# A change to a kernel

A Trainium2 kernel in raw Bass. Each change is traced through the code before it is run; then its result is given, and at the end why.

## The inputs

From the reference program:

~~~python
kernel_name = 'mk_lm_tower_d1_tok_ids1024_r4_59b096'
~~~

The reference program's inputs, by name, type and shape:

~~~text
x: int32 [16, 256]
L0_tok_W: float32 [256, 50257]
L0_attn_w_qkv: float32 [6, 256, 768]
L0_attn_w_out: float32 [6, 256, 256]
L0_attn_b_out: float32 [6, 256]
L0_attn_gamma: float32 [6, 256]
L0_attn_beta: float32 [6, 256]
L0_ffn_gate_w: float32 [256, 8]
L0_ffn_ew1: float32 [8, 256, 512]
L0_ffn_ew2: float32 [8, 256, 512]
L0_ffn_ew3: float32 [8, 512, 256]
L0_ffn_sw1: float32 [256, 512]
L0_ffn_sw2: float32 [256, 512]
L0_ffn_sw3: float32 [512, 256]
~~~

## The kernel

This version passes the check below. Parts that the changes do not touch are left out, as marked.

~~~python
from contextlib import ExitStack
import numpy as np
import concourse.bass as bass
from concourse import mybir
P = 128
def tower(nc, x_ids, tok_w, w_qkv, w_out, b_out, gamma, beta, gate_w, ew1, ew2, ew3, sw1, sw2, sw3, out):
    f32, f16, i32 = mybir.dt.float32, mybir.dt.float16, mybir.dt.int32
    ALU = mybir.AluOpType
    ACT = mybir.ActivationFunctionType
    AX = mybir.AxisListType
    NB, SEQ = x_ids.shape
    D, VOCAB = tok_w.shape
    DEPTH = w_qkv.shape[0]
    E, _, HID = ew1.shape
    TOK = NB * SEQ
    NT = TOK // P
    TB = SEQ // P
    KH = D // P
    HC = HID // P
    NE = E + 1
    ITEMS = DEPTH * NB
    EPS = 1e-5
    TOPK = 2
    SLOT_TILES = (TOK * TOPK + E * (P - 1)) // P + 1
    RING = 4
    assert SLOT_TILES % 2 == 0 and E * P > E * (P - 1)
    WS = 64.0
    KS = 4096.0
    PS = 256.0
    VCH = 512
    VBUF = 4
    VSTEP = VCH * VBUF
    VBLK = VCH // P
    STRETCH = 7
    VROWS = STRETCH * VSTEP
    NSTRETCH = -(-VOCAB // VROWS)
    def first_column(eng, step, j):
        v, last = step * VSTEP + j * VCH, VOCAB - VCH
        return eng.snap(v - (v > last) * (v - last)).with_bounds(min_val=0, max_val=last, guaranteed_mod_val=0, out_of_modulus=1)
    emb_rows = nc.dram_tensor("emb_rows", (VROWS, D), f32, kind="Internal").ap()
    x_rows = nc.dram_tensor("x_rows", (TOK + P, 2 * D), f16, kind="Internal").ap()
    acc_rows = nc.dram_tensor("acc_rows", (TOK + P, D), f32, kind="Internal").ap()
    slot_rows = nc.dram_tensor("slot_rows", (P * SLOT_TILES, 2), i32, kind="Internal").ap()
    h0_rows = nc.dram_tensor("h0_rows", (TOK, D), f32, kind="Internal").ap()
    def wait(eng, sem, value):
        if not (isinstance(value, int) and value <= 0):
            eng.wait_ge(sem, value)
    ctx = ExitStack()
    with ctx:
        def sb(name, shape, dt, where=ctx):
            return where.enter_context(nc.sbuf_tensor(name, shape, dt))
        def sem(name):
            return ctx.enter_context(nc.semaphore(name))
        X = sb("X", [P, NT, D], f32)
# ... lines 55 to 60 left out
        before = sb("before", [P, P], f16)
# ... lines 62 to 69 left out
        pb = [ctx.enter_context(nc.psum_tensor(f"bank{i}", [P, 512], f32)) for i in range(8)]
# ... lines 71 to 80 left out
        s_h0st = [sem(f"s_h0st{i}") for i in range(4)]
        s_reuse, s_passed = sem("s_reuse"), sem("s_passed")
        s_id, s_idmax, s_wstage, s_gap = sem("s_id"), sem("s_idmax"), sem("s_wstage"), sem("s_gap")
        s_st, s_stat, s_var, s_rstd, s_norm = sem("s_st"), sem("s_stat"), sem("s_var"), sem("s_rstd"), sem("s_norm")
        NG4 = NT // 4
        emb = ExitStack()
        VW = [sb(f"VW{i}", [P, KH, VCH], f32, emb) for i in range(VBUF)]
        VR = [sb(f"VR{i}", [P, VBLK, D], f32, emb) for i in range(VBUF)]
        FST = [sb(f"FST{i}", [P, KH * 2 * HID + HC * D], f32, emb) for i in range(2)]
# ... lines 90 to 94 left out
        WQKV = KH * 3 * D
        WL = WQKV + KH * D
        Wst = sb("Wst", [P, WL], f32, att)
        WSL = NB // 2
        WSN = WL // WSL
        Wsc = sb("Wsc", [P, WSN], f32, att)
        Wn = sb("Wn", [P, 2, WL], f16, att)
        Wc = sb("Wc", [P, 2, WL], f16, att)
        rows = sb("rows", [P, 2, 3, D], f32, att)
# ... lines 104 to 106 left out
        hf = sb("hf", [P, TB, D], f32, att)
        hhl = sb("hhl", [P, 2, TB, D], f16, att)
        hT = sb("hT", [P, 2, KH, SEQ], f16, att)
        EQ = sb("EQ", [P, KH, SEQ], f32, att)
        EQhl = sb("EQhl", [P, 2, KH, SEQ], f16, att)
        eqT = sb("eqT", [P, 2, TB, D], f16, att)
        EK = sb("EK", [P, TB, D], f32, att)
        khl = sb("khl", [P, 2, TB, D], f16, att)
        vT = sb("vT", [P, 2, KH, SEQ], f16, att)
        MT = sb("MT", [P, 2, KH, D], f16, att)
        PR = sb("PR", [P, 2, KH, D], f16, att)
# ... lines 118 to 120 left out
        s_rows = sem("s_rows")
        s_wsc, s_wnhi, s_wnlo = sem("s_wsc"), sem("s_wnhi"), sem("s_wnlo")
        s_wq, s_wk, s_wv, s_wo = sem("s_wq"), sem("s_wk"), sem("s_wv"), sem("s_wo")
        s_astat, s_amv, s_avar, s_arstd, s_xn = (sem(n) for n in ("s_astat", "s_amv", "s_avar", "s_arstd", "s_xn"))
        s_hg, s_hb, s_hhi, s_h, s_xb = (sem(n) for n in ("s_hg", "s_hb", "s_hhi", "s_h", "s_xb"))
        s_th, s_hT = sem("s_th"), sem("s_hT")
        s_q, s_qmax, s_nqmax, s_eq, s_eqhi, s_eqlo, s_tq, s_eqT, s_rzq = (
            sem(n) for n in ("s_q", "s_qmax", "s_nqmax", "s_eq", "s_eqhi", "s_eqlo", "s_tq", "s_eqT", "s_rzq"))
        s_k, s_kmax, s_nkmax, s_ek, s_rzk, s_rzks, s_khi, s_klo = (
            sem(n) for n in ("s_k", "s_kmax", "s_nkmax", "s_ek", "s_rzk", "s_rzks", "s_khi", "s_klo"))
        s_v, s_vhi, s_vlo = sem("s_v"), sem("s_vhi"), sem("s_vlo")
        s_m, s_mhi, s_mlo = sem("s_m"), sem("s_mhi"), sem("s_mlo")
        s_p, s_phi, s_plo = sem("s_p"), sem("s_phi"), sem("s_plo")
        s_o, s_x = sem("s_o"), sem("s_x")
        b_h, b_q, b_k, b_v, b_e, b_m, b_p, b_o = pb
        hT_ps = b_h[:, :].bitcast(f16).rearrange("p (a k n) -> p a k n", a=2, k=KH)
        eqT_ps = b_e[:, :].bitcast(f16).rearrange("p (a k n) -> p a k n", a=2, k=TB)
        q_ps = b_q[:, :].rearrange("p (k n) -> p k n", k=KH)
# ... lines 139 to 201 left out
        def stretches(eng):
            eng.wait_ge(s_idmax, 1)
            return eng.snap(eng.value_load(idmax[0:1, 0:1], min_val=0, max_val=VOCAB - 1) // VROWS + 1)
        def steps(eng):
            return eng.snap(stretches(eng) * STRETCH)
        def layer(u):
            return u // NB
        def seq(u):
            return u % NB
        def tiles(u):
            return X[:, bass.ds(seq(u) * TB, TB), :]
        def wview(w, part, j, k, c0, n):
            at = k * 3 * D + j * D + c0 if j < 3 else WQKV + k * D + c0
            return w[:, part, at:at + n]
        PARTS = [(0, 0), (0, 1), (1, 0)]
        def item_loop(eng, one, lead, prepare=False):
            for t in range(-lead, 1):
                one(t, prepare and t == 0)
            if not prepare:
                with eng.Fori(1, ITEMS - lead) as t:
                    one(t, False)
            else:
                with eng.Fori(1, NB // 2) as t:
                    one(t, True)
                with eng.Fori(NB // 2, NB) as t:
                    one(t, False)
                with eng.Fori(1, DEPTH - 1) as l:
                    with eng.Fori(0, NB // 2) as b:
                        one(eng.snap(l * NB + b), True)
                    with eng.Fori(NB // 2, NB) as b:
                        one(eng.snap(l * NB + b), False)
                with eng.Fori(ITEMS - NB, ITEMS - lead) as t:
                    one(t, False)
            for t in range(ITEMS - lead, ITEMS):
                one(t, False)
        EARLY = 2
        def have(u):
            return not isinstance(u, int) or 0 <= u < ITEMS
        @block.sync
        def _(sp):
# ... lines 242 to 244 left out
            def load_expert(e):
                if e >= 2:
                    sp.wait_ge(s_flo, e - 1)
                w1, w2, w3 = (ew1[e], ew2[e], ew3[e]) if e < E else (sw1, sw2, sw3)
                st = FST[e % 2]
                st12 = st[:, 0:FW12].rearrange("p (k w n) -> p k w n", k=KH, w=2)
                sp.dma_start(st12[:, :, 0, :], w1.rearrange("(k p) n -> p k n", p=P)).then_inc(s_fstage[e % 2], 16)
                sp.dma_start(st12[:, :, 1, :], w2.rearrange("(k p) n -> p k n", p=P)).then_inc(s_fstage[e % 2], 16)
                sp.dma_start(st[:, FW12:].rearrange("p (c n) -> p c n", c=HC),
                             w3.rearrange("(c p) n -> p c n", p=P)).then_inc(s_fstage[e % 2], 16)
# ... lines 255 to 257 left out
            def load(step, v0, j):
                if not isinstance(step, int):
                    sp.wait_ge(s_wtr[j], step)
                sp.dma_start(VW[j][:, :, :], src[:, :, bass.ds(v0, VCH)]).then_inc(s_wload[j], 16)
            for j in range(VBUF):
                load(0, j * VCH, j)
# ... lines 264 to 276 left out
            for l in range(DEPTH):
                if l:
                    sp.wait_ge(s_wsc, WSL * l)
                sp.dma_start(Wst[:, 0:WQKV].rearrange("p (k n) -> p k n", k=KH),
                             w_qkv[l].rearrange("(k p) n -> p k n", p=P)).then_inc(s_wstage, 16)
# ... lines 282 to 285 left out
                for r, v in enumerate((gamma, beta, b_out)):
                    sp.dma_start(rows[:, l % 2, r, :], v[l:l + 1, :].broadcast_to([P, D])).then_inc(s_rows, 16)
                sp.wait_ge(s_wnlo, WSL * (l + 1))
                for j, (used, ready) in enumerate(((s_q, s_wq), (s_k, s_wk), (s_v, s_wv), (s_p, s_wo))):
                    if l:
                        sp.wait_ge(used, NB * l)
# ... lines 292 to 295 left out
                    for a in range(2):
                        sp.dma_start(part(Wc, a), part(Wn, a)).then_inc(ready, 16)
            def load_h0(g):
                if g >= 2:
                    sp.wait_ge(s_h1, g - 1)
                sp.dma_start(h0b[:, g % 2, :, :], h0_rows.rearrange("(t p) d -> p t d", p=P)[:, 4 * g:4 * g + 4, :])\
                  .then_inc(s_h0ld[g % 2], 16)
# ... lines 303 to 315 left out
                             xhl[:, g % 2, :, :, :].rearrange("p t a d -> p t (a d)")).then_inc(s_xst[g % 2], 16)
            sp.wait_ge(s_scat, 16 * TOPK * NT)
            sp.dma_start(slots[:, :, :].rearrange("p t c -> p (t c)"), slot_rows.rearrange("(p t) c -> p (t c)", p=P)).then_inc(s_slots, 16)
            for g in range(NG4):
                sp.wait_ge(s_acc, 4 * (g + 1))
                sp.dma_start(acc_rows[g * 4 * P:(g + 1) * 4 * P, :].rearrange("(t p) d -> p t d", p=P),
                             X[:, 4 * g:4 * g + 4, :]).then_inc(s_accinit, 16)
            sp.wait_ge(s_sadd, 16 * SLOT_TILES)
            flat = out.rearrange("b s d -> (b s) d")
            for g in range(4):
                at = slice(g * TOK // 4, (g + 1) * TOK // 4)
                sp.dma_start(flat[at, :], acc_rows[at, :]).then_inc(s_out, 16)
            sp.wait_ge(s_out, 64)
        @block.gpsimd
        def _(pool):
            pool.memset(ident[:, :], 0.0).then_inc(s_id, 1)
            pool.memset(mhalf[:, :], -0.5)
            pool.wait_ge(s_id, 1)
            pool.affine_select(out=ident[:, :], in_=ident[:, :], compare_op=ALU.not_equal, fill=1.0, base=0,
                               pattern=[[-1, P]], channel_multiplier=1).then_inc(s_id, 1)
            pool.wait_ge(s_id, 2)
            pool.tensor_copy(ident16[:, :], ident[:, :])
            pool.memset(ones16[:, :], 1.0).then_inc(s_id, 1)
            pool.wait_ge(s_id, 3)
            pool.affine_select(out=before[:, :], in_=ones16[:, :], compare_op=ALU.is_gt, fill=0.0, base=0,
                               pattern=[[1, P]], channel_multiplier=-1).then_inc(s_const, 1)
            pool.memset(epst[:, :], EPS)
            pool.wait_ge(s_ids, 16)
            pool.sem_inc(s_reuse, 1)
            with pool.Fori(0, stretches(pool)) as q:
                for j in range(VBUF):
                    pool.wait_ge(s_wst[j], (q + 1) * (STRETCH * 16))
                pool.sem_inc(s_passed, 1)
                for t in range(NT):
                    pool.indirect_dma_start(out=X[:, t, :], out_offset=None, in_=emb_rows,
                                            in_offset=bass.IndirectOffsetOnAxis(ap=idx[:, t:t + 1], axis=0),
                                            bounds_check=VROWS - 1, oob_is_err=False)\
                        .then_inc(s_gath[t // 8], 16)
                for g in range(4):
                    pool.wait_ge(s_gath[g], (q + 1) * 128)
                pool.sem_inc(s_passed, 1)
                pool.tensor_scalar(idx[:, :], idx[:, :], -VROWS, None, ALU.add).then_inc(s_reuse, 1)
                pool.wait_ge(s_reuse, q + 2)
                pool.sem_inc(s_passed, 1)
            for g in range(4):
                pool.wait_ge(s_stat, 8 * (g + 1))
                v = mv[:, 8 * g:8 * g + 8, 1]
                pool.tensor_scalar(v, v, EPS, None, ALU.add).then_inc(s_var, 1)
                pool.wait_ge(s_var, g + 1)
                pool.tensor_tensor(rstd[:, 8 * g:8 * g + 8], v, mhalf[:, 0:8], ALU.pow).then_inc(s_rstd, 1)
            def cut(n):
                lo = bass.ds((n % WSL) * WSN, WSN)
                pool.wait_ge(s_wnhi, n + 1)
                pool.sem_inc(s_passed, 1)
                pool.tensor_tensor(Wn[:, 1, lo], Wsc[:, :], Wn[:, 0, lo], ALU.subtract).then_inc(s_wnlo, 1)
            for n in range(WSL):
                cut(n)
            def one(t, prep):
                u = t + 3
                if have(u):
                    pool.wait_ge(s_amv, u + 1)
                    pool.tensor_tensor(avar[:, :], amv[:, :, 1], epst[:, :], ALU.add).then_inc(s_avar, 1)
                    pool.wait_ge(s_avar, u + 1)
                    wait(pool, s_xn, u)
                    pool.tensor_tensor(arstd[:, :], avar[:, :], mhalf[:, 0:TB], ALU.pow).then_inc(s_arstd, 1)
                    pool.wait_ge(s_rows, 48 * (layer(u) + 1))
                    pool.wait_ge(s_xn, u + 1)
                    pool.sem_inc(s_passed, 1)
                    row = lambda r: rows[:, bass.ds(layer(u) % 2, 1), r, :].broadcast_to([P, TB, D])
                    pool.tensor_tensor(xn[:, :, :], xn[:, :, :], row(0), ALU.mult).then_inc(s_hg, 1)
                    pool.wait_ge(s_hg, u + 1)
                    wait(pool, s_th, u)
                    pool.sem_inc(s_passed, 1)
                    pool.tensor_tensor(hf[:, :, :], xn[:, :, :], row(1), ALU.add)
                    pool.tensor_tensor(hhl[:, 0, :, :], xn[:, :, :], row(1), ALU.add).then_inc(s_hhi, 1)
                    pool.wait_ge(s_hhi, u + 1)
                    pool.tensor_tensor(hhl[:, 1, :, :], hf[:, :, :], hhl[:, 0, :, :], ALU.subtract).then_inc(s_h, 1)
                    pool.tensor_tensor(tiles(u), tiles(u), row(2), ALU.add).then_inc(s_xb, 1)
                if prep:
                    cut(t + WSL if isinstance(t, int) else pool.snap(WSL * (layer(t) + 1) + t % WSL))
            item_loop(pool, one, 3, prepare=True)
            pool.wait_ge(s_x, NB + ITEMS)
            pool.iota(iota8[:, :], pattern=[[1, E]], base=0, channel_multiplier=0)
            pool.iota(iota_t[:, :], pattern=[[1, SLOT_TILES]], base=0, channel_multiplier=0)
            for c in range(TOPK):
                pool.iota(pay[:, c, :, 0], pattern=[[P, NT]], base=0, channel_multiplier=1)
            pool.iota(blank[:, :, 0], pattern=[[0, SLOT_TILES]], base=TOK, channel_multiplier=1)
            pool.memset(blank[:, :, 1], 0)
            pool.memset(zrow[:, :], 0.0).then_inc(s_ffnc, 1)
            def low(g):
                pool.wait_ge(s_fxhi, g + 1)
                pool.tensor_tensor(xhl[:, g % 2, :, 1, :], xf[:, g % 2, :, :], xhl[:, g % 2, :, 0, :], ALU.subtract).then_inc(s_fxlo, 1)
            for g in range(NG4):
                pool.wait_ge(s_stat, NT + 4 * (g + 1))
                v = mv[:, 4 * g:4 * g + 4, 1]
                pool.tensor_scalar(v, v, EPS, None, ALU.add).then_inc(s_var, 1)
                pool.wait_ge(s_var, 4 + g + 1)
                pool.tensor_tensor(rstd[:, 4 * g:4 * g + 4], v, mhalf[:, 0:4], ALU.pow).then_inc(s_rstd, 1)
                if g:
                    low(g - 1)
            low(NG4 - 1)
            pool.wait_ge(s_pay, 1)
            pool.wait_ge(s_blank, 16)
            for c in range(TOPK):
                for t in range(NT):
                    pool.indirect_dma_start(out=slot_rows, out_offset=bass.IndirectOffsetOnAxis(ap=sloti[:, 2, c, t:t + 1], axis=0),
                                            in_=pay[:, c, t, :], in_offset=None).then_inc(s_scat, 16)
            pool.wait_ge(s_slots, 16)
# ... lines 424 to 426 left out
            def gather(j):
                if j >= RING:
                    pool.wait_ge(s_tx, j - RING + 1)
                pool.indirect_dma_start(out=xg[j % RING], out_offset=None, in_=x_rows,
                                        in_offset=bass.IndirectOffsetOnAxis(ap=slots[:, j, 0:1], axis=0)).then_inc(s_xg[j % RING], 16)
            pool.wait_ge(s_texp, 1)
            for j in range(RING - 1):
                gather(j)
            for j in range(SLOT_TILES):
# ... lines 436 to 440 left out
                else:
                    pool.wait_ge(s_sadd, 16 * j)
                pool.indirect_dma_start(out=acc_rows, out_offset=bass.IndirectOffsetOnAxis(ap=slots[:, j, 0:1], axis=0),
                                        in_=yout[:, j % 2, :], in_offset=None, compute_op=ALU.add).then_inc(s_sadd, 16)
        @block.tensor
        def _(pe):
# ... lines 447 to 449 left out
            def chunk(step, j):
                pe.wait_ge(s_wload[j], (step + 1) * 16)
                if not (isinstance(step, int) and step == 0):
                    pe.wait_ge(s_wcp[j], step * 2)
                for v in range(VBLK):
                    for k in range(KH):
                        last = nc.tensor.transpose(pb[2 * j + v // 2][:, (v % 2) * D + k * P:(v % 2) * D + k * P + P],
                                                   VW[j][:, k, v * P:(v + 1) * P], ident[:, :])
                last.then_inc(s_wtr[j], 1)
            for j in range(VBUF):
                chunk(0, j)
            with pe.Fori(1, n) as step:
                for j in range(VBUF):
                    chunk(step, j)
            for j in range(VBUF):
                pe.wait_ge(s_wcp[j], n * 2)
            def product(dst, m, lhs, rhs, sem_):
                for o in range(m):
                    last = None
                    for i, (a, b) in enumerate(PARTS):
                        for k in range(2):
                            last = mm(dst[:, o, :], lhs(a, k, o), rhs(b, k), start=(i == 0 and k == 0), stop=(i == 2 and k == 1))
                last.then_inc(sem_, 1)
            def flip(dst, src, sem_):
                for a in range(2):
                    for k in range(2):
                        for t in range(2):
                            last = nc.tensor.transpose(dst[:, a, k, t * P:(t + 1) * P], src[:, a, t, k * P:(k + 1) * P], ident16[:, :])
                last.then_inc(sem_, 1)
            blk = lambda o: slice(o * P, (o + 1) * P)
            def one(t, prep):
                u = t + 1
                if have(u):
                    pe.wait_ge(s_hT, u + 1)
                    pe.wait_ge(s_wq, 32 * (layer(u) + 1))
                    wait(pe, s_eqhi, u)
                    product(q_ps, KH, lambda a, k, o: wview(Wc, a, 0, k, o * P, P), lambda b, k: hT[:, b, k, :], s_q)
                if have(t):
                    pe.wait_ge(s_eqT, t + 1)
                    pe.wait_ge(s_klo, t + 1)
                    wait(pe, s_mlo, t)
                    product(m_ps, KH, lambda a, k, o: eqT[:, a, k, blk(o)], lambda b, k: khl[:, b, k, :], s_m)
                if have(u):
                    pe.wait_ge(s_wk, 32 * (layer(u) + 1))
                    wait(pe, s_ek, u)
                    product(k_ps, TB, lambda a, k, o: hT[:, a, k, blk(o)], lambda b, k: wview(Wc, b, 1, k, 0, D), s_k)
                if have(t):
                    pe.wait_ge(s_mlo, t + 1)
                    pe.wait_ge(s_wo, 32 * (layer(t) + 1))
                    wait(pe, s_plo, t)
                    product(p_ps, KH, lambda a, k, o: MT[:, a, k, blk(o)], lambda b, k: wview(Wc, b, 3, k, 0, D), s_p)
                if have(u):
                    pe.wait_ge(s_wv, 32 * (layer(u) + 1))
                    wait(pe, s_vlo, u)
                    product(v_ps, KH, lambda a, k, o: wview(Wc, a, 2, k, o * P, P), lambda b, k: hT[:, b, k, :], s_v)
                if have(t + 2):
                    pe.wait_ge(s_h, t + 3)
                    wait(pe, s_hT, t + 2)
                    flip(hT_ps, hhl, s_th)
                if have(u):
                    pe.wait_ge(s_eqlo, u + 1)
                    wait(pe, s_eqT, u)
                    flip(eqT_ps, EQhl, s_tq)
                if have(t):
                    pe.wait_ge(s_plo, t + 1)
                    pe.wait_ge(s_vlo, t + 1)
                    wait(pe, s_x, t + NB)
                    product(o_ps, TB, lambda a, k, o: vT[:, a, k, blk(o)], lambda b, k: PR[:, b, k, :], s_o)
            item_loop(pe, one, 2)
            pe.wait_ge(s_x, NB + ITEMS)
            pe.wait_ge(s_gwlo, 1)
            def turn(g):
                pe.wait_ge(s_fxlo, g + 1)
                if g >= 2:
                    pe.wait_ge(s_xT, 2 * (g - 1))
                for a in range(2):
                    dst = pb[2 * (g % 2) + a][:, :].bitcast(f16).rearrange("p (k n) -> p k n", k=KH)
                    for k in range(KH):
                        for t in range(4):
                            last = nc.tensor.transpose(dst[:, k, t * P:(t + 1) * P], xhl[:, g % 2, t, a, k * P:(k + 1) * P], ident16[:, :])
                last.then_inc(s_fT, 1)
            def route(g):
                pe.wait_ge(s_xT, 2 * (g + 1))
                if g >= 2:
                    pe.wait_ge(s_gcp, g - 1)
                for t in range(4):
                    for i, (a, b) in enumerate(PARTS):
                        for k in range(KH):
                            last = mm(pb[4 + g % 2][:, t * E:(t + 1) * E], xT[:, a, k, (4 * g + t) * P:(4 * g + t + 1) * P],
                                      gwp[:, b, k, :], start=(i == 0 and k == 0), stop=(i == 2 and k == 1))
                last.then_inc(s_gate, 1)
            for g in range(NG4):
                turn(g)
                if g:
                    route(g - 1)
            route(NG4 - 1)
            pe.wait_ge(s_gcp, NG4)
            def ranks():
                pe.wait_ge(s_mask, 1)
                m = mask[:, :, :].rearrange("p t e -> p (t e)")
                mm(pb[6][:, 0:NT * E], before[:, :], m, start=True, stop=True)
                mm(pb[7][:, 0:NT * E], ones16[:, :], m, start=True, stop=True).then_inc(s_rank, 1)
            def cols(w, e, k, c0, n):
                if isinstance(e, int):
                    return w[:, e, k, c0:c0 + n]
                return w[:, :, :, :].rearrange("p e k n -> p (e k n)")[:, bass.ds(e + (k * w.shape[3] + c0), n)]
            def up(i, p, e, src):
                if not (isinstance(i, int) and i < 2):
                    pe.wait_ge(s_g, i - 1)
                for w in range(2):
                    for c in range(HC):
                        n_ = 0
                        for a, b in PARTS:
                            for k in range(KH):
                                last = mm(pb[2 * p + w][:, c * P:(c + 1) * P], cols((W12h, W12l)[a], e, k, w * HID + c * P, P),
                                          src(b, k), start=(n_ == 0), stop=(n_ == 5))
                                n_ += 1
                last.then_inc(s_h12, 1)
            def down(i, p, e):
                pe.wait_ge(s_glo, i + 1)
                if not isinstance(e, int) and not (isinstance(i, int) and i < NT + 2):
                    pe.wait_ge(s_yout, i - NT - 1)
                elif not (isinstance(i, int) and i < 2):
                    pe.wait_ge(s_acc, i - 1)
                n_ = 0
                for a, b in PARTS:
                    for c in range(HC):
                        last = mm(pb[4 + p][:, 0:D], gThl[:, p, a, c, :], cols((W3h, W3l)[b], e, c, 0, D), start=(n_ == 0), stop=(n_ == 11))
                        n_ += 1
                last.then_inc(s_y, 1)
            def up_shared(i, p):
                up(i, p, E, lambda b, k: xT[:, b, k, bass.ds(i * P, P)])
            up_shared(0, 0)
            up_shared(1, 1)
# ... lines 584 to 592 left out
            def which(j):
                e = pe.value_load(texp[0:1, bass.ds(j, 1)], min_val=0, max_val=E - 1)
                return pe.snap(e * (KH * 2 * HID)), pe.snap(e * (HC * D))
            def turn_slots(j, b, nth):
                p = b % 2
                pe.wait_ge(s_xg[b], 16 * nth)
                if not (isinstance(j, int) and j < 2):
                    pe.wait_ge(s_txcp, j - 1)
                dst = pb[6 + p][:, 0:D].bitcast(f16).rearrange("p (a k n) -> p a k n", a=2, k=KH)
                for a in range(2):
                    for k in range(KH):
                        last = nc.tensor.transpose(dst[:, a, k, :], xg[b][:, a * D + k * P:a * D + (k + 1) * P], ident16[:, :])
                last.then_inc(s_tx, 1)
            def up_slots(j, p, e):
                pe.wait_ge(s_txcp, j + 1)
                up(j + NT, p, e, lambda b, k: xTg[:, p, b, k, :])
# ... lines 609 to 634 left out
        def _(act):
            A = nc.scalar.activation
            def expert_high(e):
                act.wait_ge(s_fstage[e % 2], 48 * (e // 2 + 1))
                A(W12h[:, e, :, :].rearrange("p k n -> p (k n)"), FST[e % 2][:, 0:FW12], ACT.Copy, scale=WS)
                A(W3h[:, e, :, :].rearrange("p k n -> p (k n)"), FST[e % 2][:, FW12:], ACT.Copy, scale=WS).then_inc(s_fhi, 1)
# ... lines 641 to 643 left out
            def chunk(step, v0, j):
                act.wait_ge(s_wtr[j], step + 1)
                if not (isinstance(step, int) and step == 0):
                    act.wait_ge(s_wst[j], step * 16)
                A(VR[j][:, 0:2, :].rearrange("p a b -> p (a b)"), pb[2 * j][:, :], ACT.Copy).then_inc(s_wcp[j], 1)
                act.wait_ge(s_wcp[j], (step + 1) * 2)
                act.wait_ge(s_reuse, step // STRETCH + 1)
                act.dma_start(emb_rows[bass.ds(v0, VCH), :].rearrange("(v p) d -> p v d", p=P), VR[j][:, :, :]).then_inc(s_wst[j], 16)
            for j in range(VBUF):
                chunk(0, j * VCH, j)
# ... lines 654 to 657 left out
            for e in range(EARLY, NE):
                expert_high(e)
            def cut(n, l, s):
                at = bass.ds(s * WSN, WSN)
                act.wait_ge(s_wstage, 32 * (l + 1))
                wait(act, s_wnlo, n)
                A(Wsc[:, :], Wst[:, at], ACT.Copy, scale=WS).then_inc(s_wsc, 1)
                act.wait_ge(s_wsc, n + 1)
                if not (isinstance(l, int) and l == 0):
                    act.wait_ge(s_wo, 32 * l)
                A(Wn[:, 0, at], Wsc[:, :], ACT.Copy).then_inc(s_wnhi, 1)
            for n_ in range(WSL):
                cut(n_, 0, n_)
            def one(t, prep):
                u = t + 1
                if have(t):
                    act.wait_ge(s_v, t + 1)
                    wait(act, s_o, t)
                    A(vT[:, 0, :, :], v_ps, ACT.Copy, scale=1.0 / WS).then_inc(s_vhi, 1)
                if have(t):
                    act.wait_ge(s_m, t + 1)
                    act.wait_ge(s_rzq, t + 1)
                    wait(act, s_p, t)
                    for k in range(KH):
                        last = A(MT[:, 0, k, :], m_ps[:, k, :], ACT.Copy, scale=rzq[:, k:k + 1])
                    last.then_inc(s_mhi, 1)
                if have(u):
                    act.wait_ge(s_nqmax, u + 1)
                    wait(act, s_eqlo, u)
                    wait(act, s_rzq, u)
                    for k in range(KH):
                        last = A(EQ[:, k, :], q_ps[:, k, :], ACT.Exp, bias=nqmax[:, k:k + 1], scale=1.0 / WS, accum_out=zq[:, k:k + 1])
                    last.then_inc(s_eq, 1)
                    wait(act, s_tq, u)
                    for k in range(KH):
                        last = A(EQhl[:, 0, k, :], q_ps[:, k, :], ACT.Exp, bias=nqmax[:, k:k + 1], scale=1.0 / WS)
                    last.then_inc(s_eqhi, 1)
                    act.wait_ge(s_nkmax, u + 1)
                    wait(act, s_klo, u)
                    for k in range(TB):
                        last = A(EK[:, k, :], k_ps[:, k, :], ACT.Exp, bias=nkmax[:, k:k + 1], scale=1.0 / WS, accum_out=zk[:, k:k + 1])
                    last.then_inc(s_ek, 1)
                if have(t):
                    act.wait_ge(s_p, t + 1)
                    wait(act, s_o, t)
                    A(PR[:, 0, :, :], p_ps, ACT.Copy, scale=PS / (KS * WS)).then_inc(s_phi, 1)
                if have(u):
                    act.wait_ge(s_rzks, u + 1)
                    wait(act, s_m, u)
                    for k in range(TB):
                        last = A(khl[:, 0, k, :], EK[:, k, :], ACT.Copy, scale=rzks[:, k:k + 1])
                    last.then_inc(s_khi, 1)
                if have(t + 2):
                    act.wait_ge(s_th, t + 3)
                    A(hT[:, :, :, :], hT_ps, ACT.Copy).then_inc(s_hT, 1)
                if have(u):
                    act.wait_ge(s_tq, u + 1)
                    A(eqT[:, :, :, :], eqT_ps, ACT.Copy).then_inc(s_eqT, 1)
                if prep:
                    l = layer(t) + 1
                    cut(t + WSL if isinstance(t, int) else act.snap(WSL * l + t % WSL), l, t % WSL)
            item_loop(act, one, 2, prepare=True)
            act.wait_ge(s_gw, 16)
            A(gwp[:, 0, :, :], gw[:, :, :], ACT.Copy).then_inc(s_gwhi, 1)
            def turned(g):
                act.wait_ge(s_fT, g + 1)
                for a in range(2):
                    A(xT[:, a, :, g * 4 * P:(g + 1) * 4 * P],
                      pb[2 * (g % 2) + a][:, :].bitcast(f16).rearrange("p (k n) -> p k n", k=KH), ACT.Copy).then_inc(s_xT, 1)
            for g in range(NG4):
                act.wait_ge(s_xf, g + 1)
                if g >= 2:
                    act.wait_ge(s_fT, g - 1)
                    act.wait_ge(s_xst[g % 2], 16 * (g // 2))
                A(xhl[:, g % 2, :, 0, :], xf[:, g % 2, :, :], ACT.Copy).then_inc(s_fxhi, 1)
                if g:
                    turned(g - 1)
            turned(NG4 - 1)
            act.wait_ge(s_gap, 1)
            A(gexp[:, :], gap[:, :], ACT.Exp).then_inc(s_gexp, 1)
            for w in range(2):
                act.wait_ge(s_xst[w], 16 * NG4 // 2)
            def gate(i, p, between=None):
                act.wait_ge(s_h12, i + 1)
                if not (isinstance(i, int) and i < 2):
                    act.wait_ge(s_g, i - 1)
                A(silu[:, p, :, :], pb[2 * p][:, :].rearrange("p (c n) -> p c n", c=HC), ACT.Silu, scale=1.0 / WS).then_inc(s_silu, 1)
                if between:
                    between()
                act.wait_ge(s_g, i + 1)
                if not (isinstance(i, int) and i < 2):
                    act.wait_ge(s_y, i - 1)
                A(gThl[:, p, 0, :, :], gT32[:, p, :, :], ACT.Copy).then_inc(s_ghi, 1)
            gate(0, 0)
            gate(1, 1)
            with act.Fori(1, NT // 2) as h:
                i = act.snap(h * 2)
                gate(i, 0)
                gate(act.snap(i + 1), 1)
            def turned_slots(j, p):
                act.wait_ge(s_tx, j + 1)
                A(xTg[:, p, :, :, :], pb[6 + p][:, 0:D].bitcast(f16).rearrange("p (a k n) -> p a k n", a=2, k=KH), ACT.Copy)\
                    .then_inc(s_txcp, 1)
            turned_slots(0, 0)
            with act.Fori(0, SLOT_TILES // 2 - 1) as h:
                j = act.snap(h * 2)
                gate(j + NT, 0, lambda: turned_slots(j + 1, 1))
                gate(j + NT + 1, 1, lambda: turned_slots(j + 2, 0))
            gate(SLOT_TILES - 2 + NT, 0, lambda: turned_slots(SLOT_TILES - 1, 1))
            gate(SLOT_TILES - 1 + NT, 1)
        @block.vector
        def _(dve):
            V = nc.vector
            dve.wait_ge(s_idrow, 16)
            V.tensor_reduce(idmax[:, 0:1], idrow[:, :], AX.X, ALU.max).then_inc(s_idmax, 1)
            dve.wait_ge(s_idmax, 1)
            def expert_low(e):
                dve.wait_ge(s_fstage[e % 2], 48 * (e // 2 + 1))
                dve.wait_ge(s_fhi, e + 1)
                V.scalar_tensor_tensor(W12l[:, e, :, :].rearrange("p k n -> p (k n)"), FST[e % 2][:, 0:FW12], WS,
                                       W12h[:, e, :, :].rearrange("p k n -> p (k n)"), ALU.mult, ALU.subtract)
                V.scalar_tensor_tensor(W3l[:, e, :, :].rearrange("p k n -> p (k n)"), FST[e % 2][:, FW12:], WS,
                                       W3h[:, e, :, :].rearrange("p k n -> p (k n)"), ALU.mult, ALU.subtract).then_inc(s_flo, 1)
            for e in range(EARLY):
                expert_low(e)
            n = steps(dve)
            def chunk(step, j):
                dve.wait_ge(s_wtr[j], step + 1)
                if not (isinstance(step, int) and step == 0):
                    dve.wait_ge(s_wst[j], step * 16)
                V.tensor_copy(VR[j][:, 2:4, :].rearrange("p a b -> p (a b)"), pb[2 * j + 1][:, :]).then_inc(s_wcp[j], 1)
            for j in range(VBUF):
                chunk(0, j)
            with dve.Fori(1, n) as step:
                for j in range(VBUF):
                    chunk(step, j)
            for e in range(EARLY, NE):
                expert_low(e)
            for g in range(4):
                dve.wait_ge(s_gath[g], (n // STRETCH) * 128)
                for t in range(8 * g, 8 * g + 8):
                    V.bn_stats(stats[:, t % 8, :], X[:, t, :]).then_inc(s_st, 1)
                dve.wait_ge(s_st, 8 * (g + 1))
                for t in range(8 * g, 8 * g + 8):
                    V.bn_aggr(mv[:, t, :], stats[:, t % 8:t % 8 + 1, :]).then_inc(s_stat, 1)
                dve.wait_ge(s_h0st[g], 16)
                dve.wait_ge(s_rstd, g + 1)
                for t in range(8 * g, 8 * g + 8):
                    last = V.tensor_scalar(X[:, t, :], X[:, t, :], mv[:, t, 0:1], rstd[:, t:t + 1], ALU.subtract, ALU.mult)
                    if t % TB == TB - 1:
                        last.then_inc(s_x, 1)
            def norm(u):
                dve.wait_ge(s_arstd, u + 1)
                wait(dve, s_hhi, u)
                for k in range(TB):
                    last = V.tensor_scalar(xn[:, k, :], X[:, bass.ds(seq(u) * TB + k, 1), :].rearrange("p a n -> p (a n)"),
                                           amv[:, k, 0:1], arstd[:, k:k + 1], ALU.subtract, ALU.mult)
                last.then_inc(s_xn, 1)
            def add(t):
                dve.wait_ge(s_o, t + 1)
                dve.wait_ge(s_xb, t + 1)
                V.scalar_tensor_tensor(tiles(t), o_ps, 1.0 / PS, tiles(t), ALU.mult, ALU.add).then_inc(s_x, 1)
            def one(t, prep):
                u, w = t + 1, t + 3
                if have(t - 1):
                    add(t - 1)
                if have(t):
                    dve.wait_ge(s_vhi, t + 1)
                    V.scalar_tensor_tensor(vT[:, 1, :, :], v_ps, 1.0 / WS, vT[:, 0, :, :], ALU.mult, ALU.subtract).then_inc(s_vlo, 1)
                if have(u):
                    dve.wait_ge(s_q, u + 1)
                    V.tensor_reduce(qmax[:, :], q_ps, AX.X, ALU.max).then_inc(s_qmax, 1)
                    dve.wait_ge(s_qmax, u + 1)
                    wait(dve, s_eqhi, u)
                    V.tensor_scalar(nqmax[:, :], qmax[:, :], -1.0 / WS, None, ALU.mult).then_inc(s_nqmax, 1)
                if have(w):
                    dve.wait_ge(s_x, w + 1)
                    for k in range(TB):
                        V.bn_stats(stats[:, k, :], X[:, bass.ds(seq(w) * TB + k, 1), :].rearrange("p a n -> p (a n)")).then_inc(s_astat, 1)
                if have(t):
                    dve.wait_ge(s_mhi, t + 1)
                    if have(w):
                        dve.wait_ge(s_astat, (w + 1) * TB)
                        wait(dve, s_avar, w)
                    for k in range(KH):
                        last = V.scalar_tensor_tensor(MT[:, 1, k, :], m_ps[:, k, :], rzq[:, k:k + 1], MT[:, 0, k, :], ALU.mult, ALU.subtract)
                    last.then_inc(s_mlo, 1)
                if have(w):
                    if not have(t):
                        dve.wait_ge(s_astat, (w + 1) * TB)
                        wait(dve, s_avar, w)
                    for k in range(TB):
                        last = V.bn_aggr(amv[:, k, :], stats[:, k:k + 1, :])
                    last.then_inc(s_amv, 1)
                if have(u):
                    dve.wait_ge(s_k, u + 1)
                    V.tensor_reduce(kmax[:, :], k_ps, AX.X, ALU.max).then_inc(s_kmax, 1)
                    dve.wait_ge(s_kmax, u + 1)
                    V.tensor_scalar(nkmax[:, :], kmax[:, :], -1.0 / WS, None, ALU.mult).then_inc(s_nkmax, 1)
                    dve.wait_ge(s_eqhi, u + 1)
                    V.reciprocal(rzq[:, :], zq[:, :]).then_inc(s_rzq, 1)
                    V.tensor_tensor(EQhl[:, 1, :, :], EQ[:, :, :], EQhl[:, 0, :, :], ALU.subtract).then_inc(s_eqlo, 1)
                    dve.wait_ge(s_ek, u + 1)
                    V.reciprocal(rzk[:, :], zk[:, :]).then_inc(s_rzk, 1)
                    dve.wait_ge(s_rzk, u + 1)
                    V.tensor_scalar(rzks[:, :], rzk[:, :], KS, None, ALU.mult).then_inc(s_rzks, 1)
                if have(t):
                    dve.wait_ge(s_phi, t + 1)
                    V.scalar_tensor_tensor(PR[:, 1, :, :], p_ps, PS / (KS * WS), PR[:, 0, :, :], ALU.mult, ALU.subtract).then_inc(s_plo, 1)
                if have(u):
                    dve.wait_ge(s_rzks, u + 1)
                    dve.wait_ge(s_khi, u + 1)
                    for k in range(TB):
                        last = V.scalar_tensor_tensor(khl[:, 1, k, :], EK[:, k, :], rzks[:, k:k + 1], khl[:, 0, k, :], ALU.mult, ALU.subtract)
                    last.then_inc(s_klo, 1)
                if have(w):
                    norm(w)
            item_loop(dve, one, 3)
            add(ITEMS - 1)
            dve.wait_ge(s_x, NB + ITEMS)
            def gates_out(g):
                dve.wait_ge(s_gate, g + 1)
                V.tensor_copy(gates[:, 4 * g:4 * g + 4, :], pb[4 + g % 2][:, 0:4 * E].rearrange("p (t e) -> p t e", t=4)).then_inc(s_gcp, 1)
            dve.wait_ge(s_gwhi, 1)
            V.tensor_tensor(gwp[:, 1, :, :], gw[:, :, :], gwp[:, 0, :, :], ALU.subtract).then_inc(s_gwlo, 1)
            def add_h0(g):
                x4 = X[:, 4 * g:4 * g + 4, :]
                dve.wait_ge(s_h0ld[g % 2], 16 * (g // 2 + 1))
                V.tensor_tensor(x4, x4, h0b[:, g % 2, :, :], ALU.add).then_inc(s_h1, 1)
                dve.wait_ge(s_h1, g + 1)
                half = 4 * (g % 2)
                for t in range(4):
                    V.bn_stats(stats[:, half + t, :], X[:, 4 * g + t, :]).then_inc(s_st, 1)
                dve.wait_ge(s_st, NT + 4 * (g + 1))
                for t in range(4):
                    V.bn_aggr(mv[:, 4 * g + t, :], stats[:, half + t:half + t + 1, :]).then_inc(s_stat, 1)
            add_h0(0)
            for g in range(NG4):
                if g + 1 < NG4:
                    add_h0(g + 1)
                dve.wait_ge(s_rstd, 4 + g + 1)
                if g >= 2:
                    dve.wait_ge(s_fxlo, g - 1)
                for t in range(4):
                    last = V.tensor_scalar(xf[:, g % 2, t, :], X[:, 4 * g + t, :], mv[:, 4 * g + t, 0:1], rstd[:, 4 * g + t:4 * g + t + 1],
                                           ALU.subtract, ALU.mult)
                last.then_inc(s_xf, 1)
                if g >= 2:
                    gates_out(g - 2)
            gates_out(NG4 - 2)
            gates_out(NG4 - 1)
            count = [0]
            def link(ins):
                count[0] += 1
                ins.then_inc(s_route, 1)
                dve.wait_ge(s_route, count[0])
            dve.wait_ge(s_gcp, NG4)
            for w in range(2):
                dve.wait_ge(s_xst[w], 16 * NG4 // 2)
            for t in range(NT):
                last = V.max(top8[:, t, :], gates[:, t, :])
            link(last)
            for t in range(NT):
# ... lines 921 to 924 left out
            link(V.tensor_copy(iota8f[:, :], iota8[:, :]))
            V.tensor_tensor(gap[:, :], top8[:, :, 1], top8[:, :, 0], ALU.subtract).then_inc(s_gap, 1)
            dve.wait_ge(s_gexp, 1)
            link(V.tensor_scalar(gden[:, :], gexp[:, :], 1.0, None, ALU.add))
# ... lines 929 to 936 left out
            def gated(i, p):
                dve.wait_ge(s_silu, i + 1)
                if not (isinstance(i, int) and i < 2):
                    dve.wait_ge(s_ghi, i - 1)
                V.scalar_tensor_tensor(gT32[:, p, :, :], pb[2 * p + 1][:, :].rearrange("p (c n) -> p c n", c=HC), 1.0 / WS,
                                       silu[:, p, :, :], ALU.mult, ALU.mult).then_inc(s_g, 1)
            def glow(i, p):
                dve.wait_ge(s_ghi, i + 1)
                V.tensor_tensor(gThl[:, p, 1, :, :], gT32[:, p, :, :], gThl[:, p, 0, :, :], ALU.subtract).then_inc(s_glo, 1)
            def share(i, p):
                dve.wait_ge(s_y, i + 1)
                x = X[:, bass.ds(i, 1), :].rearrange("p a n -> p (a n)")
                V.scalar_tensor_tensor(x, pb[4 + p][:, 0:D], 1.0 / WS, x, ALU.mult, ALU.add).then_inc(s_acc, 1)
            for i in range(2):
# ... lines 951 to 969 left out
            while step < E:
                V.tensor_copy(ends[:, 1 - at, 0:step], ends[:, at, 0:step])
                link(V.tensor_tensor(ends[:, 1 - at, step:], ends[:, at, step:], ends[:, at, 0:E - step], ALU.add))
                at, step = 1 - at, 2 * step
            link(V.tensor_tensor(ends[:, 2, :], ends[:, at, :], ends[:, 4, :], ALU.subtract))
            link(V.tensor_scalar(ends[:, 3, :], ends[:, 2, :], float(P), None, ALU.mult))
            link(V.tensor_tensor(scan[:, 1 - src, :, :], scan[:, src, :, :], totals[:, :, :], ALU.subtract))
            link(V.tensor_tensor(place[:, :, :], place[:, :, :], scan[:, 1 - src, :, :], ALU.add))
            link(V.tensor_tensor(place[:, :, :], place[:, :, :], ends[:, 3:4, :].broadcast_to(shape), ALU.add))
# ... lines 979 to 1002 left out
            def weigh(j, p):
                dve.wait_ge(s_y, j + NT + 1)
                if not (isinstance(j, int) and j < 2):
                    dve.wait_ge(s_sadd, (j - 1) * 16)
                w = slots[:, bass.ds(j, 1), 1:2].bitcast(f32).rearrange("p a n -> p (a n)")
                V.tensor_scalar(yout[:, p, :], pb[4 + p][:, 0:D], w, None, ALU.mult).then_inc(s_yout, 1)
            def pair(j, first=False):
                gated(j + NT, 0)
                if not first:
                    weigh(j - 1, 1)
                glow(j + NT, 0)
                gated(j + NT + 1, 1)
                weigh(j, 0)
                glow(j + NT + 1, 1)
# ... lines 1017 to 1021 left out
_INS = ["x", "L0_tok_W", "L0_attn_w_qkv", "L0_attn_w_out", "L0_attn_b_out", "L0_attn_gamma", "L0_attn_beta",
        "L0_ffn_gate_w", "L0_ffn_ew1", "L0_ffn_ew2", "L0_ffn_ew3", "L0_ffn_sw1", "L0_ffn_sw2", "L0_ffn_sw3"]
def kernel(**inputs):
# ... lines 1025 to 1028 left out
    for name in _INS:
        a = np.ascontiguousarray(inputs[name])
        arrays[f"in_{name}"] = a
        args.append(nc.dram_tensor(f"in_{name}", a.shape, mybir.dt.from_np(a.dtype), kind="ExternalInput").ap())
    shape = (*inputs["x"].shape, inputs["L0_tok_W"].shape[0])
    args.append(nc.dram_tensor("out_rows", shape, mybir.dt.float32, kind="ExternalOutput").ap())
# ... lines 1035 to 1037 left out
~~~

## The check

Each version is built for the chip and then run in the instruction-level simulator with its race detector on. The run must end, and the outputs must be finite and agree with the reference within bounds. A version can fail by a data race, a semaphore race, a deadlock, NaN or inf, wrong values, a read of memory that it has not written, or a refusal by the build. The simulator fills memory that was never written with NaN and refuses most reads of bytes that still belong to an earlier tile.

## Change 1, to the kernel above

~~~diff
--- before.py
+++ after.py
@@ -357,19 +357,19 @@
                 pool.tensor_scalar(idx[:, :], idx[:, :], -VROWS, None, ALU.add).then_inc(s_reuse, 1)
                 pool.wait_ge(s_reuse, q + 2)
                 pool.sem_inc(s_passed, 1)
+            def cut(n):
+                lo = bass.ds((n % WSL) * WSN, WSN)
+                pool.wait_ge(s_wnhi, n + 1)
+                pool.sem_inc(s_passed, 1)
+                pool.tensor_tensor(Wn[:, 1, lo], Wsc[:, :], Wn[:, 0, lo], ALU.subtract).then_inc(s_wnlo, 1)
             for g in range(4):
                 pool.wait_ge(s_stat, 8 * (g + 1))
                 v = mv[:, 8 * g:8 * g + 8, 1]
                 pool.tensor_scalar(v, v, EPS, None, ALU.add).then_inc(s_var, 1)
                 pool.wait_ge(s_var, g + 1)
                 pool.tensor_tensor(rstd[:, 8 * g:8 * g + 8], v, mhalf[:, 0:8], ALU.pow).then_inc(s_rstd, 1)
-            def cut(n):
-                lo = bass.ds((n % WSL) * WSN, WSN)
-                pool.wait_ge(s_wnhi, n + 1)
-                pool.sem_inc(s_passed, 1)
-                pool.tensor_tensor(Wn[:, 1, lo], Wsc[:, :], Wn[:, 0, lo], ALU.subtract).then_inc(s_wnlo, 1)
-            for n in range(WSL):
-                cut(n)
+                for n in range(WSL * max(g - 1, 0) // 3, WSL * g // 3):
+                    cut(n)
             def one(t, prep):
                 u = t + 3
                 if have(u):
@@ -493,6 +493,10 @@
                     pe.wait_ge(s_wk, 32 * (layer(u) + 1))
                     wait(pe, s_ek, u)
                     product(k_ps, TB, lambda a, k, o: hT[:, a, k, blk(o)], lambda b, k: wview(Wc, b, 1, k, 0, D), s_k)
+                if have(t + 2):
+                    pe.wait_ge(s_h, t + 3)
+                    wait(pe, s_hT, t + 2)
+                    flip(hT_ps, hhl, s_th)
                 if have(t):
                     pe.wait_ge(s_mlo, t + 1)
                     pe.wait_ge(s_wo, 32 * (layer(t) + 1))
@@ -502,10 +506,6 @@
                     pe.wait_ge(s_wv, 32 * (layer(u) + 1))
                     wait(pe, s_vlo, u)
                     product(v_ps, KH, lambda a, k, o: wview(Wc, a, 2, k, o * P, P), lambda b, k: hT[:, b, k, :], s_v)
-                if have(t + 2):
-                    pe.wait_ge(s_h, t + 3)
-                    wait(pe, s_hT, t + 2)
-                    flip(hT_ps, hhl, s_th)
                 if have(u):
                     pe.wait_ge(s_eqlo, u + 1)
                     wait(pe, s_eqT, u)
@@ -793,13 +793,19 @@
                     chunk(step, j)
             for e in range(EARLY, NE):
                 expert_low(e)
-            for g in range(4):
+            def first_stats(g):
                 dve.wait_ge(s_gath[g], (n // STRETCH) * 128)
+                if g:
+                    dve.wait_ge(s_stat, 8 * g)
                 for t in range(8 * g, 8 * g + 8):
                     V.bn_stats(stats[:, t % 8, :], X[:, t, :]).then_inc(s_st, 1)
                 dve.wait_ge(s_st, 8 * (g + 1))
                 for t in range(8 * g, 8 * g + 8):
                     V.bn_aggr(mv[:, t, :], stats[:, t % 8:t % 8 + 1, :]).then_inc(s_stat, 1)
+            first_stats(0)
+            for g in range(4):
+                if g < 3:
+                    first_stats(g + 1)
                 dve.wait_ge(s_h0st[g], 16)
                 dve.wait_ge(s_rstd, g + 1)
                 for t in range(8 * g, 8 * g + 8):
@@ -861,6 +867,8 @@
                     V.reciprocal(rzk[:, :], zk[:, :]).then_inc(s_rzk, 1)
                     dve.wait_ge(s_rzk, u + 1)
                     V.tensor_scalar(rzks[:, :], rzk[:, :], KS, None, ALU.mult).then_inc(s_rzks, 1)
+                if have(w):
+                    norm(w)
                 if have(t):
                     dve.wait_ge(s_phi, t + 1)
                     V.scalar_tensor_tensor(PR[:, 1, :, :], p_ps, PS / (KS * WS), PR[:, 0, :, :], ALU.mult, ALU.subtract).then_inc(s_plo, 1)
@@ -870,8 +878,6 @@
                     for k in range(TB):
                         last = V.scalar_tensor_tensor(khl[:, 1, k, :], EK[:, k, :], rzks[:, k:k + 1], khl[:, 0, k, :], ALU.mult, ALU.subtract)
                     last.then_inc(s_klo, 1)
-                if have(w):
-                    norm(w)
             item_loop(dve, one, 3)
             add(ITEMS - 1)
             dve.wait_ge(s_x, NB + ITEMS)
~~~

### Trace

1. Hunks in order.
 - Pool: `cut` is defined earlier, and its WSL calls are spread over the g loop. Touches Wn, Wsc, s_wnhi, s_wnlo, mv, rstd.
 - PE: `flip(hT_ps, hhl, s_th)` for item t+2 moves from after the v product to before the p and v products. Touches b_h, hhl, s_h, s_hT, s_th and, through ACT, hT.
 - DVE: the start-up statistics run one group ahead as `first_stats`, with a new wait on s_stat. Touches stats, mv, X.
 - DVE: `norm(w)` moves before the PR and khl low parts. Touches xn, arstd, amv, s_xn.

2. Pool ranges. `flip` walks two t blocks and SEQ = TB*P, so TB = 2. The gathers use 4 groups of 8, so NT = 32, NB = 16, WSL = 8. g=0 gives range(0,0); g=1 gives range(0,2); g=2 gives range(2,5); g=3 gives range(5,8). The cuts are 0..7, each once and in order.

3. Can Pool now block on ACT in a cycle? At g=1, cut(0) waits `s_wnhi, 1`. ACT's first cut needs s_wstage 32 and its own earlier expert_high calls. Those depend on s_fstage and on s_flo, which DVE finishes before first_stats(0). ACT cut(1) waits s_wnlo 1, which Pool's cut(0) gives. Nothing printed in that chain needs rstd of group 2. SP's lines before staging are partly left out, so any wait there is unseen; the printed lines show no cycle.

4. Does the early cut overwrite live emb memory? Pool has already waited on `s_wst[j]` for every stretch, and s_stat 16 follows all of DVE's expert_low. s_wnhi follows ACT's FST reads. The write of Wn part 1 is behind those readers.

5. DVE start-up. first_stats(1) writes stats slots 0..7, which group 0's bn_aggr reads. `dve.wait_ge(s_stat, 8 * g)` asks for 8, the eight completed aggregations; g=3 asks for 24. Pool's in-place variance add covers mv of group g, while bn_aggr writes group g+1, so the bytes are disjoint. Trip g=0: stats 1, then rstd 1, normalise 0. Trip g=2: stats 3, then rstd 3. Trip g=3: only normalise. Pool needs s_stat 24 after its cuts 0 and 1, and DVE reaches that after rstd 1. No cycle there.

6. Moved norm. norm(w) waits s_arstd w+1 and s_hhi w. For t=-1, w=2: hhi of item 1 needs s_th 1, which is flip(0), issued by PE in trip -2. In general s_hhi w = t+3 needs flip(t+1), in PE trip t-1. xn is still protected by s_hhi, because Pool's hf read precedes the hhi instruction on the same in-order queue. This move holds.

7. Can PE hang at the moved flip? In trip t it needs s_h t+3, so norm(t+2) from DVE trip t-1, whose preceding waits on other engines end at s_ek t+1 from k(t) in PE trip t-1. All of that lies in earlier PE trips. Pool's hhi for item t+2 also needs s_th t+2, from PE trip t-1. Progress is possible.

8. What did the flip's old place protect? hT is `[P, 2, KH, SEQ]`, with one copy. ACT refills it with `act.wait_ge(s_th, t + 3)` and `A(hT[:, :, :, :], hT_ps, ACT.Copy)`. Its readers are PE's q(u), k(u) and v(u), u = t+1; v uses `lambda b, k: hT[:, b, k, :]`. In the old order s_th t+3 came after v(u), and matmuls complete in program order, so the copy was behind all three readers. Now PE issues q(u), m(t), k(u), flip(t+2), p(t), v(u).

9. First trip, t=-1: PE runs q(0), k(0), flip(1) raising s_th to 2, then waits s_wv 32 and runs v(0) from hT item 0. ACT in its t=-1 trip does EQ(0), EK(0) and khl(0), waits s_th 2 and writes item 1 into hT. Does another ACT wait cover v(0)? The ones before the copy are s_nqmax 1, s_nkmax 1 and s_rzks 1, which come from q, k and EK. `act.wait_ge(s_v, t + 1)` for item 0 comes only in trip 0. Nothing closes this.

10. Middle trip, t=5: ACT also waits s_p 6, but p(5) precedes v(6) on PE, so it shows nothing about v(6). s_rzks 7 and s_m are earlier too. The copy of item 7 into hT is unordered with v(6)'s read of item 6. At t = ITEMS-3 the same pair remains; in the next trip t+2 is out of range and no flip follows.

11. b_h itself remains safe: flip(t+2) waits s_hT t+2, so the previous copy out of the bank has finished. hhl is released by s_th after the flip reads it.

12. Weighing: the statistics, cut and norm moves hold on the printed lines. The moved flip releases ACT to overwrite the single hT while the v product may still read it, starting at item 0 and recurring in each trip with a following item. Stale or mixed values would depend on timing, but the missing order exists on every schedule. A data race on hT in SBUF is the expected first failure.

Verdict before the run: it fails with a data race (chance of passing: 4 in 100).

### Result

The version failed with a data race.

~~~text
RaceCondition: Single-core race (core 0)
WRITE(hT) without proper synchronization with prior op READ(hT) which is PE instruction #275, but this WRITE is only synchronized with PE instructions through #264.
Prior Instruction I-2032 :  PE Matmult out=[dt.float32@bank3_set+256:[[512, 128], [1, 256]]] in=[dt.float16@hT_set:[[1024, 128], [1, 256]], dt.float16@Wc_set+2688:[[4096, 128], [1, 128]]] start_tensor_calc=False stop_tensor_calc=False tile_size=(128, 128) tile_position=(0, 0) 
Current Instruction I-6262 : ACT Activation wait:S[s_th]>=2 out=[dt.float16@hT_set:[[1024, 128], [1, 1024]]] in=[dt.float16@bank0_set:[[1024, 128], [1, 1024]], 0, 1, 0] func=ActivationFunctionType.Copy  update:S[s_hT]++1
~~~

## Trying a fix

Steps 8 and 9 found this fault: PE #275, reading `hT_set` and `Wc_set+2688` into `bank3_set+256`, belongs to the v product for item 0. ACT's copy I-6262 waits only `S[s_th]>=2`, so it is ordered through PE #264 alone. The copy must wait for v(u), while the early flip can stay.

~~~diff
--- before.py
+++ after.py
@@ -710,4 +710,5 @@
                 if have(t + 2):
                     act.wait_ge(s_th, t + 3)
+                    wait(act, s_v, t + 2)
                     A(hT[:, :, :, :], hT_ps, ACT.Copy).then_inc(s_hT, 1)
                 if have(u):
~~~

`s_v` at t+2 means v(t+1) has finished, and q and k precede it on PE, so every `hT` reader is closed. At t=-2 the helper skips the zero wait. v(t+1) needs `s_vlo` t+1 and an earlier `s_hT`, neither held up by this copy, and the next `s_v` increment follows the copy. The moved statistics, cuts and norm could still hide a race involving left-out lines, but the printed order favours a pass. Chance of passing: 88 in 100.

The patched version passed the check.

The run confirms that the wait on `s_v` closes the race; the patched version was not run on a chip. It cures the fault: from t=-1 on, the copy follows v(t+1), the last reader of hT in the trip. The flip stays early, but the copy can no longer overlap the v product. No printed line shows a second place to mend, and no run tested the other moved hunks alone.

## Why change 1 failed

A buffer with one copy may be refilled only after its last reader. Before the change that order came from position alone: `flip(hT_ps, hhl, s_th)` stood behind q, k and v on the PE, so `s_th` covered each reader of hT. The Trainium skill (TensorE: Matmul & The Clock Gate) states that matmuls complete in program order, so the increment on the last matmul of v(u) shows that its reads are over.

The Trainium skill (The Big Picture) says engines synchronise only through semaphores and calls unsynchronised access a real hazard. On a chip, the failing version could form v from item 1's hT instead of item 0's (not run).

The trace in hindsight. The forecast of a data race on hT was right, and steps 8 and 9 decided it. The run of change 1 reported only this race. The patched version keeps the moved cuts, `first_stats` and `norm`, and it passed, so the simulator accepts them together with the early flip; this agrees with steps 2 to 7 and 11. Step 3 rested partly on left-out SP lines. Step 9 calls t=-1 the first trip, but `item_loop(pe, one, 2)` starts at t=-2, where only flip(0) runs; t=-1 is the first trip in which the PE reads hT, so its conclusion stands. The trace named no second fault.

To carry over. When a block that increments a semaphore moves ahead of other work of its engine, list every buffer that the waiter overwrites. Check that each reader on that engine still precedes the increment, or that the waiter also waits for that reader in another way.
